# Reordering of the pipelined item schedule (first-half list, between-slots and score placement), with the start-up wait for weights split in two

A Trainium2 kernel in raw Bass, reviewed for correctness before it was run.

## The reference

~~~python
import numpy as np
import jax
import jax.numpy as jnp
def _softmax(x, axis=-1):
    return jax.nn.softmax(x, axis=axis)
def _gelu(x):
    return jax.nn.gelu(x, approximate=True)
def _silu(x):
    return jax.nn.silu(x)
def _sigmoid(x):
    return jax.nn.sigmoid(x)
def _layernorm(x, axis=-1, eps=1e-05):
    m = jnp.mean(x, axis=axis, keepdims=True)
    v = jnp.var(x, axis=axis, keepdims=True)
    return (x - m) / jnp.sqrt(v + eps)
def _scatter_add(tgt, idx, src, axis=0):
    return tgt.at[idx].add(src)
def _segment_sum(src, seg, n):
    return jax.ops.segment_sum(src, seg, n)
kernel_name = 'mk_sandwich_d1_jaxref_r4_a15259'
def setup_inputs(seed: int=0):
    np.random.seed(seed)
    _w = jnp.asarray
    def _L0_attn_setup():
        import jax, jax.numpy as jnp
        import numpy as np
        D_MODEL = 256
        NHEAD = 16
        HEAD_DIM = D_MODEL // NHEAD
        def _rope(x, sin, cos):
            half = x.shape[-1] // 2
            x1, x2 = (x[..., :half], x[..., half:])
            rotated = jnp.concatenate([-x2, x1], axis=-1)
            return x * cos + rotated * sin
        key = jax.random.key(seed)
        ks = jax.random.split(key, 9)
        s = 0.02
        x = jax.random.normal(ks[0], (2, 512, D_MODEL), dtype=jnp.float32)
        Wq = jax.random.normal(ks[1], (D_MODEL, D_MODEL), dtype=jnp.float32) * s
        bq = jnp.zeros((D_MODEL,), jnp.float32)
        Wk = jax.random.normal(ks[2], (D_MODEL, D_MODEL), dtype=jnp.float32) * s
        bk = jnp.zeros((D_MODEL,), jnp.float32)
        Wv = jax.random.normal(ks[3], (D_MODEL, D_MODEL), dtype=jnp.float32) * s
        bv = jnp.zeros((D_MODEL,), jnp.float32)
        Wo = jax.random.normal(ks[4], (D_MODEL, D_MODEL), dtype=jnp.float32) * s
        bo = jnp.zeros((D_MODEL,), jnp.float32)
        return {'x': x, 'Wq': Wq, 'bq': bq, 'Wk': Wk, 'bk': bk, 'Wv': Wv, 'bv': bv, 'Wo': Wo, 'bo': bo}
    _L0_attn_in = _L0_attn_setup()
    def _L0_ffn_setup():
        import jax, jax.numpy as jnp
        import numpy as np
        D_MODEL = 256
        H_SHARED = 512
        H_ROUTED = 256
        N_EXPERTS = 8
        TOP_K = 2
        key = jax.random.key(seed)
        ks = jax.random.split(key, 8)
        B, T = (2, 512)
        sc_d = 1.0 / np.sqrt(D_MODEL)
        sc_hs = 1.0 / np.sqrt(H_SHARED)
        sc_hr = 1.0 / np.sqrt(H_ROUTED)
        return {'x': jax.random.normal(ks[0], (B, T, D_MODEL), dtype=jnp.float32), 'router_w': jax.random.normal(ks[1], (N_EXPERTS, D_MODEL), dtype=jnp.float32) * sc_d, 'router_bias': jnp.zeros((N_EXPERTS,), dtype=jnp.float32), 'sw1': jax.random.normal(ks[2], (D_MODEL, H_SHARED), dtype=jnp.float32) * sc_d, 'sw3': jax.random.normal(ks[3], (D_MODEL, H_SHARED), dtype=jnp.float32) * sc_d, 'sw2': jax.random.normal(ks[4], (H_SHARED, D_MODEL), dtype=jnp.float32) * sc_hs, 'ew1': jax.random.normal(ks[5], (N_EXPERTS, D_MODEL, H_ROUTED), dtype=jnp.float32) * sc_d, 'ew2': jax.random.normal(ks[6], (N_EXPERTS, H_ROUTED, D_MODEL), dtype=jnp.float32) * sc_hr}
    _L0_ffn_in = _L0_ffn_setup()
    _d = {'L0_attn_x': _L0_attn_in['x'], 'L0_attn_Wq': _L0_attn_in['Wq'], 'L0_attn_bq': _L0_attn_in['bq'], 'L0_attn_Wk': _L0_attn_in['Wk'], 'L0_attn_bk': _L0_attn_in['bk'], 'L0_attn_Wv': _L0_attn_in['Wv'], 'L0_attn_bv': _L0_attn_in['bv'], 'L0_attn_Wo': _L0_attn_in['Wo'], 'L0_attn_bo': _L0_attn_in['bo'], 'L0_ffn_router_w': _L0_ffn_in['router_w'], 'L0_ffn_router_bias': _L0_ffn_in['router_bias'], 'L0_ffn_sw1': _L0_ffn_in['sw1'], 'L0_ffn_sw3': _L0_ffn_in['sw3'], 'L0_ffn_sw2': _L0_ffn_in['sw2'], 'L0_ffn_ew1': _L0_ffn_in['ew1'], 'L0_ffn_ew2': _L0_ffn_in['ew2']}
    _x0 = _d['L0_attn_x']
    _d['L0_attn_x'] = jax.random.normal(jax.random.fold_in(jax.random.key(seed), 1), (32, 512, 256), dtype=_x0.dtype)
    del _x0
    return _d
def reference(L0_attn_x, L0_attn_Wq, L0_attn_bq, L0_attn_Wk, L0_attn_bk, L0_attn_Wv, L0_attn_bv, L0_attn_Wo, L0_attn_bo, L0_ffn_router_w, L0_ffn_router_bias, L0_ffn_sw1, L0_ffn_sw3, L0_ffn_sw2, L0_ffn_ew1, L0_ffn_ew2):
    def _L0_attn_ref(x, Wq, bq, Wk, bk, Wv, bv, Wo, bo):
        import jax, jax.numpy as jnp
        import numpy as np
        D_MODEL = 256
        NHEAD = 16
        HEAD_DIM = D_MODEL // NHEAD
        def _rope(x, sin, cos):
            half = x.shape[-1] // 2
            x1, x2 = (x[..., :half], x[..., half:])
            rotated = jnp.concatenate([-x2, x1], axis=-1)
            return x * cos + rotated * sin
        B, L, D = x.shape
        H, Dh = (NHEAD, HEAD_DIM)
        q = (x @ Wq.T + bq).reshape(B, L, H, Dh)
        k = (x @ Wk.T + bk).reshape(B, L, H, Dh)
        v = (x @ Wv.T + bv).reshape(B, L, H, Dh)
        inv_freq = 1.0 / 10000.0 ** (jnp.arange(0, Dh, 2, dtype=jnp.float32) / Dh)
        t = jnp.arange(L, dtype=jnp.float32)
        freqs = jnp.einsum('i,j->ij', t, inv_freq)
        emb = jnp.concatenate([freqs, freqs], axis=-1)
        cos = jnp.cos(emb)[None, :, None, :]
        sin = jnp.sin(emb)[None, :, None, :]
        q = _rope(q, sin, cos)
        k = _rope(k, sin, cos)
        scores = jnp.einsum('bqhd,bkhd->bhqk', q, k) / jnp.sqrt(jnp.float32(Dh))
        attn = jax.nn.softmax(scores, axis=-1)
        out = jnp.einsum('bhqk,bkhd->bqhd', attn, v).reshape(B, L, D)
        return out @ Wo.T + bo
    def _L0_ffn_ref(x, router_w, router_bias, sw1, sw3, sw2, ew1, ew2):
        import jax, jax.numpy as jnp
        import numpy as np
        D_MODEL = 256
        H_SHARED = 512
        H_ROUTED = 256
        N_EXPERTS = 8
        TOP_K = 2
        B, T, C = x.shape
        xf = x.reshape(-1, C)
        shared_out = jax.nn.silu(xf @ sw1) * (xf @ sw3) @ sw2
        s = jax.nn.sigmoid((xf @ router_w.T).astype(jnp.float32))
        sel_scores = s + router_bias.astype(jnp.float32)
        _, topk_idx = jax.lax.top_k(sel_scores, TOP_K)
        s_sel = jnp.take_along_axis(s, topk_idx, axis=1)
        denom = s_sel.sum(axis=1, keepdims=True)
        gates = jnp.where(denom > 1e-09, s_sel / (denom + 1e-09), 1.0 / TOP_K).astype(x.dtype)
        one_hot = jax.nn.one_hot(topk_idx, N_EXPERTS, dtype=x.dtype)
        comb = jnp.einsum('nke,nk->ne', one_hot, gates)
        h = jax.nn.gelu(jnp.einsum('nd,edh->neh', xf, ew1), approximate=False)
        y = jnp.einsum('neh,ehd->ned', h, ew2)
        routed_out = jnp.einsum('ned,ne->nd', y, comb)
        return (shared_out + routed_out).reshape(B, T, C)
    x = L0_attn_x
    x = x + _layernorm(_L0_attn_ref(_layernorm(x, axis=-1), L0_attn_Wq, L0_attn_bq, L0_attn_Wk, L0_attn_bk, L0_attn_Wv, L0_attn_bv, L0_attn_Wo, L0_attn_bo), axis=-1)
    x = x + _layernorm(_L0_ffn_ref(_layernorm(x, axis=-1), L0_ffn_router_w, L0_ffn_router_bias, L0_ffn_sw1, L0_ffn_sw3, L0_ffn_sw2, L0_ffn_ew1, L0_ffn_ew2), axis=-1)
    return x
_drawn_inputs = setup_inputs
def setup_inputs(seed=0):
    import zlib
    import numpy as np
    out = dict(_drawn_inputs(seed))
    spreads = {'L0_attn_bq': (0.0, 0.7),
     'L0_attn_bk': (0.0, 0.8),
     'L0_attn_bv': (0.0, 0.1),
     'L0_attn_bo': (0.0, 0.1),
     'L0_ffn_router_bias': (0.0, 0.1)}
    factors = {'L0_attn_Wq': 3.175, 'L0_attn_Wk': 3.162}
    for name, (base, spread) in spreads.items():
        noise = np.random.default_rng([zlib.crc32(name.encode()), seed]).standard_normal(out[name].shape)
        drawn = base * np.exp(spread * noise) if base else spread * noise
        out[name] = jnp.asarray(drawn.astype(out[name].dtype))
    for name, factor in factors.items():
        out[name] = (out[name] * factor).astype(out[name].dtype)
    return out
~~~

## The kernel before

This version passed the check below.

Parts that the change does not touch are left out, as marked.

~~~python
import concourse.bass as bass
from concourse import mybir
from contextlib import ExitStack
F32 = mybir.dt.float32
F16 = mybir.dt.float16
U32 = mybir.dt.uint32
ACT = mybir.ActivationFunctionType
ALU = mybir.AluOpType
AX = mybir.AxisListType
NB, L, D = 32, 512, 256
H, DH = 16, 16
HS, HR, NE = 512, 256, 8
P = 128
NT = L // P
KT = D // P
MS = HS // P
MR = HR // P
EPS = 1e-5
WS = 64.0
SM = float(DH) ** -0.5
QK0 = 0
WV0 = QK0 + KT * 2 * D
WO0 = WV0 + KT * D
SA0 = WO0 + KT * D
SB0 = SA0 + KT * HS
SD0 = SB0 + KT * HS
EU0 = SD0 + MS * D
ED0 = EU0 + NE * KT * HR
RW0 = ED0 + NE * MR * D
WCOLS = RW0 + KT * NE
NCH = 7
CH = WCOLS // NCH
assert CH * NCH == WCOLS and CH <= 4 * L
NS = H * 2
NQ = 16
KR = 66
FIRST_HALF = (
    ["V0", "V1", "OT3", "D2", "AT0", "AT1", "D3", "WO0", "WO1", "LNO1", "D4", "D5", "LNO2", "D6", "D7", "LNC1",
     "D8", "D9", "LNC2", "D10", "D11", "XT0", "XT1"]
    + [f"D{n}" for n in range(12, 16)] + ["LNF1", "U0", "U1", "LNF2"] + [f"U{n}" for n in range(2, 14)]
    + ["LNA1", "U14", "MT", "U15", "LNA2"] + [f"S{n}" for n in range(2 * MS)]
)
BETWEEN = {1: ["XA0"], 2: ["XA1"], 3: ["RT"], 4: ["Q0"], 5: ["GATE"], 6: ["OT0"], 7: ["Q1"], 8: ["DS0"], 9: ["Q2"],
           10: ["OT1"], 11: ["DS1"], 12: ["Q3"], 13: ["D0"], 14: ["OT2"], 15: ["D1"]}
EARLY = ("DS0", "DS1", "D0", "D1")
SCORES_AT = "21101000110000000000000001110010122222212221000000000000"
def stage_of(item):
    if item[:2] in ("OT",):
        return "c" if item == "OT3" else "b"
    if item[0] == "V" or item == "MT":
        return "b"
    if item in EARLY:
        return "c"
    if item[0] == "D" or item[:3] == "LNF":
        return "d"
    if item[:2] == "XA" or item[0] == "Q" or item[:3] == "LNA":
        return "a"
    return "c"
SHIFT = {"a": 1, "b": 0, "c": -1, "d": -2}
USES_BANK = ("OT", "V", "DS", "AT", "D", "WO", "XT", "U", "S", "MT", "XA", "RT", "Q")
def uses_bank(item):
    return not item.startswith("LN") and item != "GATE"
def first_half():
    done = 0
    for n, item in enumerate(FIRST_HALF):
        upto = done + int(SCORES_AT[n])
        yield range(done, upto), item
        done = upto
    assert done == NS
class Step:
    def __init__(self, i, at, base, per):
        self.i, self.at, self.base, self.per = i, at, base, per
        self.has = {s: 0 <= at + SHIFT[s] < NB for s in SHIFT}
        self.plan, self.used = {}, [0, 0, 0]
        order = [x for _, x in first_half()] + [x for n in range(NQ) for x in BETWEEN.get(n, [])]
        n = 0
        for item in order:
            if uses_bank(item) and self.has[stage_of(item)]:
                self.plan[item] = (n % 3, self.used[n % 3])
                self.used[n % 3] += 1
                n += 1
    def count(self, stage, per, c):
        return self.i * per + (SHIFT[stage] * per + c)
    def first(self, stage):
        return self.at + SHIFT[stage] == 0
    def bank(self, item):
        return self.plan[item][0]
    def nth(self, item):
        bank, nth = self.plan[item]
        n = self.base[bank] + nth + 1
        return n if self.per is None else self.i * self.per[bank] + (n - self.at * self.per[bank])
    def refills(self, item):
        return self.base[self.plan[item][0]] + self.plan[item][1] > 0
def steps():
    base, out = [0, 0, 0], []
    for at in range(-1, NB + 2):
        s = Step(at, at, list(base), None)
        out.append(s)
        base = [b + u for b, u in zip(base, s.used)]
    return out
LOOP = (2, NB - 2)
def walk(eng, body):
    every = steps()
    for s in every:
        if s.at < LOOP[0] or s.at > LOOP[1]:
            body(s)
        elif s.at == LOOP[0]:
            with eng.Fori(LOOP[0], LOOP[1] + 1) as i:
                body(Step(i, s.at, s.base, list(s.used)))
def block_program(nc, x, wall, bqk, rows, tabs, iota, ident, zeros, out):
    ctx = ExitStack()
    with ctx:
        def sb(name, shape, dt):
            return ctx.enter_context(nc.sbuf_tensor(name, shape, dt))
        def sem(name):
            return ctx.enter_context(nc.semaphore(name))
        w_hi = sb("w_hi", [P, WCOLS], F16)
        w_lo = sb("w_lo", [P, WCOLS], F16)
        ident32 = sb("ident32", [P, P], F32)
        ident16 = sb("ident16", [P, P], F16)
        bqk_sb = sb("bqk_sb", [P, 4], F32)
        rows_sb = sb("rows_sb", [P, 2 * D + NE], F32)
        tabs_sb = sb("tabs_sb", [P, 2, L], F32)
        iota_sb = sb("iota_sb", [P, NE], F32)
        minus_half = sb("minus_half", [P, NT], F32)
        bv_b, bo_b, rb_b = rows_sb[:, 0:D], rows_sb[:, D:2 * D], rows_sb[:, 2 * D:]
        xin = sb("xin", [P, NT, D], F32)
        xnT_h = sb("xnT_h", [P, KT, L], F16)
        xnT_l = sb("xnT_l", [P, KT, L], F16)
        rope = sb("rope", [P, 2, L], F32)
        hid = rope
        rot_h = sb("rot_h", [P, 2, 2, L], F16)
        rot_l = sb("rot_l", [P, 2, 2, L], F16)
        qS = sb("qS", [P, H, L], F16)
        kS = sb("kS", [P, H, L], F16)
        vaug = sb("vaug", [P, NT, H, 32], F32)
        negm = sb("negm", [P, NT, H], F32)
        mcols = sb("mcols", [P, NT, 2 * H], F16)
        mrows = sb("mrows", [2 * H, L], F16)
        probs = sb("probs", [P, 2, 4, L], F32)
        oT = sb("oT", [P, 2, L], F32)
        recip = sb("recip", [P, 4, NT * 4], F32)
        tok = sb("tok", [P, NT, D], F32)
        cT_h = sb("cT_h", [P, KT, L], F16)
        cT_l = sb("cT_l", [P, KT, L], F16)
        x1 = sb("x1", [P, NT, D], F32)
        x1old = sb("x1old", [P, NT, D], F32)
        eh_h = sb("eh_h", [P, NE * MR, L], F16)
        eh_l = sb("eh_l", [P, NE * MR, L], F16)
        sh_h = sb("sh_h", [P, MS, L], F16)
        sh_l = sb("sh_l", [P, MS, L], F16)
        y = sb("y", [P, NT, D], F32)
        st6 = sb("st6", [P, 4, NT, 6], F32)
        mv = sb("mv", [P, 4, NT, 2], F32)
        veps = sb("veps", [P, 4, NT], F32)
        rstd = sb("rstd", [P, 4, NT], F32)
        negmean = sb("negmean", [P, 4, NT], F32)
        shift = sb("shift", [P, 4, NT], F32)
        carry = sb("carry", [P, 8], F32)
        gexp = sb("gexp", [P, NT, NE], F32)
        gs = sb("gs", [P, NT, NE], F32)
        gsel = sb("gsel", [P, NT, NE], F32)
        gtop = sb("gtop", [P, NT, NE], F32)
        gidx = sb("gidx", [P, NT, NE], U32)
        gidf = sb("gidf", [P, NT, 2], F32)
        gone = sb("gone", [P, 2, NT, NE], F32)
        gmask = sb("gmask", [P, NT, NE], F32)
        gss = sb("gss", [P, NT, NE], F32)
        gden = sb("gden", [P, 4, NT], F32)
        gtmp = sb("gtmp", [P, 2, NT, NE], F32)
        comb = sb("comb", [P, NT, NE], F32)
        psum = ctx.enter_context(nc.psum_tensor("psum", [P, 8 * L], F32))
        def pair(n):
            return psum[:, (n % 2) * 2 * L:(n % 2 + 1) * 2 * L]
        pv = psum[:, 4 * L:5 * L]
        def bank(n):
            return psum[:, (5 + n) * L:(6 + n) * L]
        w_loaded = [sem("w_loaded0"), sem("w_loaded1")]
        c_loaded = sem("c_loaded")
        c_made = sem("c_made")
        p_made = sem("p_made")
        w_hi_made = sem("w_hi_made")
        w_lo_made = sem("w_lo_made")
        x_loaded = sem("x_loaded")
        xres_loaded = sem("xres_loaded")
        x1_kept = sem("x1_kept")
        rep_done = [sem("rep_done0"), sem("rep_done1")]
        m_loaded = sem("m_loaded")
        stored = sem("stored")
        filled = [sem(f"filled{b}") for b in range(3)]
        emptied = [sem(f"emptied{b}") for b in range(3)]
        scores_full = sem("scores_full")
        scores_max = sem("scores_max")
        scoresT_full = sem("scoresT_full")
        exp_done = sem("exp_done")
        pv_done = sem("pv_done")
        oT_ready = sem("oT_ready")
        m_split = sem("m_split")
        xT_hi = sem("xT_hi")
        cT_hi = sem("cT_hi")
        rope_sum = sem("rope_sum")
        rope_hi = sem("rope_hi")
        rope_lo = sem("rope_lo")
        sh_hi = sem("sh_hi")
        h_lo = sem("h_lo")
        recip_ready = sem("recip_ready")
# ... lines 207 to 212 left out
        A_, O_, C_, F_ = range(4)
        REP = 9 * 16
        NLN = 2 * NT + 2
        GST = 25
        block = ctx.enter_context(nc.Block())
        @block.sync
        def _(sp):
            for c in range(NCH):
                if c >= 2:
                    sp.wait_ge(w_lo_made, c - 1)
                sp.dma_start(probs[:, c % 2, :, :].rearrange("p a b -> p (a b)")[:, 0:CH],
                             wall[:, c * CH:(c + 1) * CH]).then_inc(w_loaded[c % 2], 16)
                if c == 1:
                    for dst, src in ((ident32[:, :], ident), (bqk_sb[:, :], bqk), (rows_sb[:, :], rows),
# ... lines 227 to 232 left out
            def body(s):
# ... lines 234 to 244 left out
                    sp.dma_start(x1old[:, :, :], x1[:, :, :]).then_inc(x1_kept, 16)
                if s.has["b"]:
                    src = seq(x, s, "b")
                    if not s.first("b"):
                        sp.wait_ge(x1_kept, s.count("b", 16, 0))
                    sp.dma_start(x1[:, :, :], src).then_inc(xres_loaded, 16)
                    sp.wait_ge(emptied[s.bank("MT")], s.nth("MT"))
                    for r in range(2):
                        sp.dma_start(qS[64 + r:65 + r, :, :], mrows[H * r:H * (r + 1), :]).then_inc(m_loaded, 16)
                if s.has["a"]:
                    for half in range(2):
                        hs = slice(8 * half, 8 * half + 8)
                        if s.has["b"]:
                            sp.wait_ge(scoresT_full, s.count("b", 2 * NQ, NQ * (half + 1)))
                        sp.dma_start(qS[64:66, hs, :], zeros).then_inc(rep_done[half], 16)
                        sp.wait_ge(rope_lo, s.count("a", 4, 2 * half + 2))
                        for r in range(4):
                            sp.dma_start(qS[DH * r:DH * (r + 1), hs, :],
                                         (rot_h, rot_l, rot_h, rot_l)[r][:, 0, half, :]).then_inc(rep_done[half], 16)
                            sp.dma_start(kS[DH * r:DH * (r + 1), hs, :],
                                         (rot_h, rot_h, rot_l, rot_l)[r][:, 1, half, :]).then_inc(rep_done[half], 16)
            walk(sp, body)
            sp.wait_ge(stored, 16 * NB)
        @block.tensor
        def _(pe):
            mm = nc.tensor.matmul
            def three(dst, terms):
                n = 3 * len(terms)
                k = 0
                for lh, ll, rh, rl in terms:
                    for a, b in ((lh, rh), (lh, rl), (ll, rh)):
                        last = mm(dst, a, b, start=(k == 0), stop=(k == n - 1))
                        k += 1
                return last
            def claim(s, item):
                if s.refills(item):
                    pe.wait_ge(emptied[s.bank(item)], s.nth(item) - 1)
                return bank(s.bank(item)), filled[s.bank(item)]
            def features(s, item, w0, width, kts, xh, xl):
                dst, sig = claim(s, item)
                three(dst, [(w_hi[:, w0 + kt * width:w0 + kt * width + P], w_lo[:, w0 + kt * width:w0 + kt * width + P],
                             xh[:, kt, :], xl[:, kt, :]) for kt in range(kts)]).then_inc(sig, 1)
            def tokens(s, item, tp, w0, kts, xh, xl, k0=0):
                dst, sig = claim(s, item)
                for u in range(2):
                    t = 2 * tp + u
                    last = three(dst[:, u * D:(u + 1) * D],
                                 [(xh[:, k0 + k, t * P:(t + 1) * P], xl[:, k0 + k, t * P:(t + 1) * P],
                                   w_hi[:, w0 + k * D:w0 + (k + 1) * D], w_lo[:, w0 + k * D:w0 + (k + 1) * D])
                                  for k in range(kts)])
                last.then_inc(sig, 1)
            def turned(s, item, src):
                dst, sig = claim(s, item)
                for t in range(NT):
                    last = nc.tensor.transpose(dst[:, t * P:(t + 1) * P], src(t), ident32[:, :])
                last.then_inc(sig, 1)
            def scores(s, n):
                h = n // 2
                if n % 16 == 0:
                    pe.wait_ge(rep_done[n // 16], s.count("b", REP, REP))
                if n >= 2:
                    pe.wait_ge(scores_max, s.count("b", NS, n - 1))
                elif not s.first("b"):
                    pe.wait_ge(exp_done, s.count("b", NS, n - 1))
                for u in range(2):
                    q0 = (2 * (n % 2) + u) * P
                    last = mm(pair(n)[:, u * L:(u + 1) * L], qS[0:KR, h, q0:q0 + P], kS[0:KR, h, :],
                              start=True, stop=True)
                last.then_inc(scores_full, 1)
            def scoresT(s, n, p):
                g, kt = n // 4, n % 4
                m = 2 * n + p
                if m == 0:
                    pe.wait_ge(m_loaded, s.count("b", 32, 32))
                if m < 2:
                    pe.wait_ge(scores_max, s.count("b", NS, NS - 1 + m))
                else:
                    pe.wait_ge(exp_done, s.count("b", NS, m - 1))
                for u in range(2):
                    h = 4 * g + 2 * p + u
                    last = mm(pair(m)[:, u * L:(u + 1) * L], kS[0:KR, h, kt * P:(kt + 1) * P], qS[0:KR, h, :],
                              start=True, stop=True)
                last.then_inc(scoresT_full, 1)
            def weighted(s, n):
                g, kt = n // 4, n % 4
                if n == 0:
                    pe.wait_ge(emptied[s.bank("V1")], s.nth("V1"))
                if kt == 0 and not (g == 0 and s.first("b")):
                    pe.wait_ge(oT_ready, s.count("b", 4, g))
                pe.wait_ge(exp_done, s.count("b", NS, 2 * n + 2))
                for j in range(4):
                    last = mm(pv[32 * j:32 * j + 32, :], vaug[:, kt, 4 * g + j, :], probs[:, n % 2, j, :],
                              start=(kt == 0), stop=(kt == 3))
                last.then_inc(pv_done, 1)
            def item_pe(s, item):
                if item[:2] == "OT":
                    g = int(item[2:])
                    pe.wait_ge(oT_ready, s.count(stage_of(item), 4, g + 1))
                    turned(s, item, lambda t: oT[:, g % 2, t * P:(t + 1) * P])
                elif item[:2] == "AT":
                    kt = int(item[2:])
                    pe.wait_ge(emptied[s.bank("OT3")], s.nth("OT3"))
                    turned(s, item, lambda t: tok[:, t, kt * P:(kt + 1) * P])
                elif item[:2] == "XT":
                    kt = int(item[2:])
                    pe.wait_ge(applied[C_], s.count("c", NT, NT))
                    turned(s, item, lambda t: tok[:, t, kt * P:(kt + 1) * P])
                elif item[:2] == "XA":
                    kt = int(item[2:])
                    pe.wait_ge(applied[A_], s.count("a", NT, NT))
                    turned(s, item, lambda t: xin[:, t, kt * P:(kt + 1) * P])
                elif item[0] == "V":
                    tokens(s, item, int(item[1:]), WV0, KT, xnT_h, xnT_l)
                elif item[:2] == "WO":
                    for kt in range(KT):
                        pe.wait_ge(emptied[s.bank(f"AT{kt}")], s.nth(f"AT{kt}"))
                    tokens(s, item, int(item[2:]), WO0, KT, cT_h, cT_l)
                elif item[:2] == "DS":
                    pe.wait_ge(h_lo, s.count("c", NE * MR + MS, NE * MR + MS))
                    tokens(s, item, int(item[2:]), SD0, MS, sh_h, sh_l)
                elif item[0] == "D":
                    e, tp = divmod(int(item[1:]), 2)
                    tokens(s, item, tp, ED0 + e * MR * D, MR, eh_h, eh_l, MR * e)
                elif item[0] == "U":
                    e, m = divmod(int(item[1:]), MR)
                    if item == "U0":
                        for kt in range(KT):
                            pe.wait_ge(emptied[s.bank(f"XT{kt}")], s.nth(f"XT{kt}"))
                    features(s, item, EU0 + e * KT * HR + m * P, HR, KT, cT_h, cT_l)
                elif item[0] == "S":
                    m, ab = divmod(int(item[1:]), 2)
                    features(s, item, (SA0, SB0)[ab] + m * P, HS, KT, cT_h, cT_l)
                elif item[0] == "Q":
                    n = int(item[1:])
                    half, w = divmod(n, 2)
                    if n == 0:
                        for kt in range(KT):
                            pe.wait_ge(emptied[s.bank(f"XA{kt}")], s.nth(f"XA{kt}"))
                    features(s, item, QK0 + w * D + half * P, 2 * D, KT, xnT_h, xnT_l)
                elif item == "RT":
                    dst, sig = claim(s, item)
                    for t in range(NT):
                        ts = slice(t * P, (t + 1) * P)
                        k = 0
                        for kt in range(KT):
                            rw = slice(RW0 + kt * NE, RW0 + (kt + 1) * NE)
                            for a, b in ((cT_h, w_hi), (cT_h, w_lo), (cT_l, w_hi), (cT_l, w_lo)):
                                last = mm(dst[:, t * NE:(t + 1) * NE], a[:, kt, ts], b[:, rw],
                                          start=(k == 0), stop=(k == 4 * KT - 1))
                                k += 1
                    last.then_inc(sig, 1)
                elif item == "MT":
                    dst, sig = claim(s, item)
                    pe.wait_ge(m_split, s.count("b", 2, 2))
                    half = dst[:, 0:L // 2].bitcast(F16)
                    for t in range(NT):
                        last = nc.tensor.transpose(half[0:2 * H, t * P:(t + 1) * P], mcols[:, t, :], ident16[:, :])
                    last.then_inc(sig, 1)
            pe.wait_ge(c_made, 2)
            pe.wait_ge(p_made, 3)
            pe.wait_ge(w_lo_made, NCH)
            def body(s):
                for tiles, item in first_half():
                    if s.has["b"]:
                        for n in tiles:
                            scores(s, n)
                    if s.has[stage_of(item)]:
                        item_pe(s, item)
                for n in range(NQ):
                    if s.has["b"]:
                        for p in range(2):
                            scoresT(s, n, p)
                        if n >= 1:
                            weighted(s, n - 1)
                    for item in BETWEEN.get(n, []):
                        if s.has[stage_of(item)]:
                            item_pe(s, item)
                if s.has["b"]:
                    weighted(s, NQ - 1)
            walk(pe, body)
        @block.scalar
        def _(act):
            A = nc.scalar.activation
            def item_act(s, item):
                if item in ("LNO2", "LNC2", "LNF2"):
                    k = "AOCF".index(item[2])
                    dst, src = {"O": (tok, tok), "C": (tok, x1), "F": (y, y)}[item[2]]
                    act.wait_ge(rstd_ready[k], s.count(stage_of(item), 2, 2))
                    for t in range(NT):
                        A(dst[:, t, :], src[:, t, :], ACT.Identity, scale=rstd[:, k, t:t + 1],
                          bias=shift[:, k, t:t + 1]).then_inc(applied[k], 1)
                if item[:2] in ("AT", "XT", "XA"):
                    kt = int(item[2:])
                    act.wait_ge(filled[s.bank(item)], s.nth(item))
                    src = bank(s.bank(item))
                    if item[:2] == "XA":
                        if s.has["b"]:
                            act.wait_ge(emptied[s.bank("V1")], s.nth("V1"))
                        A(xnT_h[:, kt, :], src, ACT.Identity).then_inc(xT_hi, 1)
                    else:
                        if item[:2] == "XT":
                            act.wait_ge(emptied[s.bank("WO1")], s.nth("WO1"))
                        A(cT_h[:, kt, :], src, ACT.Identity).then_inc(cT_hi, 1)
                elif item[:2] == "DS":
                    tp = int(item[2:])
                    act.wait_ge(filled[s.bank(item)], s.nth(item))
                    src = bank(s.bank(item))
                    if not s.first("c"):
                        act.wait_ge(stored, s.count("c", 16, 0))
                    A(y[:, 2 * tp:2 * tp + 2, :].rearrange("p a b -> p (a b)"), src, ACT.Identity,
                      scale=1.0 / WS).then_inc(emptied[s.bank(item)], 1)
                elif item[0] == "U":
                    n = int(item[1:])
                    act.wait_ge(filled[s.bank(item)], s.nth(item))
                    src = bank(s.bank(item))
                    if n >= 2 or not s.first("c"):
                        act.wait_ge(h_lo, s.count("c", NE * MR + MS, n - 1))
                    if n == 0:
                        act.wait_ge(rope_lo, s.count("b", 4, 4) if s.has["b"] else 4 * NB)
                    A(hid[:, n % 2, :], src, ACT.Gelu, scale=1.0 / WS)
                    A(eh_h[:, n, :], src, ACT.Gelu, scale=1.0 / WS).then_inc(emptied[s.bank(item)], 1)
                elif item[0] == "S":
                    m, ab = divmod(int(item[1:]), 2)
                    if ab == 0:
                        act.wait_ge(filled[s.bank(item)], s.nth(item))
                        src = bank(s.bank(item))
                        act.wait_ge(h_lo, s.count("c", NE * MR + MS, NE * MR + m - 1))
                        A(hid[:, m % 2, :], src, ACT.Silu, scale=1.0 / WS).then_inc(emptied[s.bank(item)], 1)
                elif item == "RT":
                    act.wait_ge(filled[s.bank(item)], s.nth(item))
                    src = bank(s.bank(item))
                    if not s.first("c"):
                        act.wait_ge(gate_step, s.count("c", GST, 0))
                    A(gexp[:, :, :].rearrange("p a b -> p (a b)"), src[:, 0:NT * NE], ACT.Exp,
                      scale=-1.0 / WS).then_inc(emptied[s.bank(item)], 1)
            def exps(s, n, p):
                m = 2 * n + p
                act.wait_ge(scoresT_full, s.count("b", NS, m + 1))
                if p == 0 and (n >= 2 or not s.first("b")):
                    act.wait_ge(pv_done, s.count("b", NQ, n - 1))
                A(probs[:, n % 2, 2 * p:2 * p + 2, :].rearrange("p a b -> p (a b)"), pair(m), ACT.Exp,
                  scale=SM).then_inc(exp_done, 1)
            def group_out(s, g):
                act.wait_ge(pv_done, s.count("b", NQ, 4 * g + 4))
                if g >= 2:
                    act.wait_ge(emptied[s.bank(f"OT{g - 2}")], s.nth(f"OT{g - 2}"))
                elif g == 1 and s.has["c"]:
                    act.wait_ge(emptied[s.bank("OT3")], s.nth("OT3"))
                A(oT[:, g % 2, :], pv, ACT.Identity).then_inc(oT_ready, 1)
            for c in range(NCH):
                act.wait_ge(w_loaded[c % 2], 16 * (c // 2 + 1))
                A(w_hi[:, c * CH:(c + 1) * CH], probs[:, c % 2, :, :].rearrange("p a b -> p (a b)")[:, 0:CH],
                  ACT.Identity, scale=WS).then_inc(w_hi_made, 1)
            def body(s):
                for _, item in first_half():
                    if s.has[stage_of(item)]:
                        item_act(s, item)
                for n in range(NQ):
                    if s.has["b"]:
                        for p in range(2):
                            exps(s, n, p)
                        if n >= 4 and n % 4 == 0:
                            group_out(s, n // 4 - 1)
                    for item in BETWEEN.get(n, []):
                        if s.has[stage_of(item)]:
                            item_act(s, item)
                if s.has["b"]:
                    group_out(s, 3)
            walk(act, body)
        @block.gpsimd
        def _(pool):
            TT = nc.gpsimd.tensor_tensor
            def flat(a):
                return a[:, :, :].rearrange("p a b -> p (a b)")
            nc.gpsimd.memset(vaug[:, :, :, :], 1.0).then_inc(p_made, 1)
            pool.wait_ge(p_made, 1)
            nc.gpsimd.memset(kS[64:66, :, :], 1.0).then_inc(p_made, 1)
            pool.wait_ge(p_made, 2)
            nc.gpsimd.memset(minus_half[:, :], -0.5).then_inc(p_made, 1)
            pool.wait_ge(p_made, 3)
            def item_pool(s, item):
                if item[:2] == "LN" and item[3] == "1":
                    k = "AOCF".index(item[2])
                    pool.wait_ge(ln_step[k], s.count(stage_of(item), NLN, NLN))
                    TT(rstd[:, k, :], veps[:, k, :], minus_half[:, :], ALU.pow).then_inc(rstd_ready[k], 1)
                    pool.wait_ge(rstd_ready[k], s.count(stage_of(item), 2, 1))
                    TT(shift[:, k, :], negmean[:, k, :], rstd[:, k, :], ALU.mult).then_inc(rstd_ready[k], 1)
                elif item == "LNO2":
                    pool.wait_ge(applied[O_], s.count("c", NT, NT))
                    pool.wait_ge(xres_loaded, s.count("c", 16, 16))
                    TT(flat(x1), flat(x1), flat(tok), ALU.add).then_inc(x1_ready, 1)
                elif item == "LNF2":
                    pool.wait_ge(applied[F_], s.count("d", NT, NT))
                    pool.wait_ge(x1_kept, s.count("d", 16, 16))
                    TT(flat(y), flat(y), flat(x1old), ALU.add).then_inc(y_ready, 1)
                elif item[0] == "U":
                    n = int(item[1:])
                    pool.wait_ge(emptied[s.bank(item)], s.nth(item))
                    TT(eh_l[:, n, :], hid[:, n % 2, :], eh_h[:, n, :], ALU.subtract).then_inc(h_lo, 1)
                elif item[0] == "S" and int(item[1:]) % 2:
                    m = int(item[1:]) // 2
                    pool.wait_ge(sh_hi, s.count("c", MS, m + 1))
                    TT(sh_l[:, m, :], hid[:, m % 2, :], sh_h[:, m, :], ALU.subtract).then_inc(h_lo, 1)
            def body(s):
                for _, item in first_half():
                    if s.has[stage_of(item)]:
                        item_pool(s, item)
                for n in range(NQ):
                    for item in BETWEEN.get(n, []):
                        if s.has[stage_of(item)]:
                            item_pool(s, item)
            walk(pool, body)
        @block.vector
        def _(dve):
            V = nc.vector
            def norm_stats(s, k, src):
                st = "acc d".replace(" ", "")[k]
                c = lambda n: s.count(st, NLN, n)
                for t in range(NT):
                    V.bn_stats(st6[:, k, t, :], src[:, t, :]).then_inc(ln_step[k], 1)
                dve.wait_ge(ln_step[k], c(NT))
                V.memset(carry[:, k:k + 1], 0.0)
                for t in range(NT):
# ... lines 568 to 577 left out
            def gates(s):
# ... lines 579 to 619 left out
                step(V.tensor_tensor(comb[:, :, :], gtmp[:, 0, :, :], gtmp[:, 1, :, :], ALU.add))
                assert k[0] == GST, k[0]
            def item_dve(s, item):
                if uses_bank(item):
                    done = emptied[s.bank(item)]
                if item[:2] == "OT":
                    g = int(item[2:])
                    dve.wait_ge(filled[s.bank(item)], s.nth(item))
                    src = bank(s.bank(item))
                    if item == "OT0" and s.has["c"]:
                        dve.wait_ge(emptied[s.bank("XT1")], s.nth("XT1"))
                    stage = stage_of(item)
                    v = src.rearrange("p (a c) -> p a c", c=32)
# ... lines 633 to 660 left out
                elif item[:2] == "WO":
# ... lines 662 to 667 left out
                    last.then_inc(done, 1)
                elif item == "LNO1":
                    for tp in range(2):
                        dve.wait_ge(emptied[s.bank(f"WO{tp}")], s.nth(f"WO{tp}"))
                    norm_stats(s, O_, tok)
                elif item == "LNC1":
                    dve.wait_ge(x1_ready, s.count("c", 1, 1))
                    norm_stats(s, C_, x1)
                elif item[:2] == "DS":
                    pass
                elif item[0] == "D":
# ... lines 679 to 689 left out
                    last.then_inc(done, 1)
                elif item == "LNF1":
                    for n in (14, 15):
                        dve.wait_ge(emptied[s.bank(f"D{n}")], s.nth(f"D{n}"))
                    norm_stats(s, F_, y)
                elif item == "LNA1":
                    dve.wait_ge(x_loaded, s.count("a", 16, 16))
                    norm_stats(s, A_, xin)
                elif item == "LNA2":
                    norm_apply(s, A_, xin, xin)
                elif item[0] == "S" and int(item[1:]) % 2:
# ... lines 701 to 708 left out
                elif item[0] == "Q":
# ... lines 710 to 713 left out
                    if n == 0 and s.has["c"]:
                        dve.wait_ge(h_lo, s.count("c", NE * MR + MS, NE * MR + MS))
                    if n > 0 or not s.first("a"):
                        dve.wait_ge(rope_lo, s.count("a", 4, n))
# ... lines 718 to 732 left out
                    V.tensor_tensor(rot_l[:, w, half, :], rope[:, 0, :], rot_h[:, w, half, :],
                                    ALU.subtract).then_inc(rope_lo, 1)
                elif item == "GATE":
                    dve.wait_ge(emptied[s.bank("RT")], s.nth("RT"))
                    gates(s)
                elif item == "MT":
                    dve.wait_ge(scores_max, s.count("b", NS, NS))
                    V.tensor_copy(mcols[:, :, 0:H], negm[:, :, :]).then_inc(m_split, 1)
# ... lines 741 to 759 left out
            dve.wait_ge(p_made, 3)
            for c in range(NCH):
                dve.wait_ge(w_hi_made, c + 1)
                cols = slice(c * CH, (c + 1) * CH)
                V.scalar_tensor_tensor(w_lo[:, cols], probs[:, c % 2, :, :].rearrange("p a b -> p (a b)")[:, 0:CH],
                                       WS, w_hi[:, cols], ALU.mult, ALU.subtract).then_inc(w_lo_made, 1)
            def body(s):
                for tiles, item in first_half():
# ... lines 768 to 772 left out
                for n in range(NQ):
                    for item in BETWEEN.get(n, []):
                        if s.has[stage_of(item)]:
                            item_dve(s, item)
            walk(dve, body)
_PARAMS = ["x", "wall", "bqk", "rows", "tabs", "iota", "ident", "zeros"]
def kernel(L0_attn_x, L0_attn_Wq, L0_attn_bq, L0_attn_Wk, L0_attn_bk, L0_attn_Wv, L0_attn_bv, L0_attn_Wo, L0_attn_bo,
# ... lines 780 to 809 left out
    args = [nc.dram_tensor(f"{k}_dram", arrays[k].shape, mb.dt.from_np(arrays[k].dtype), kind="ExternalInput").ap()
            for k in _PARAMS]
    args.append(nc.dram_tensor("out_dram", (NB, L, D), mb.dt.float32, kind="ExternalOutput").ap())
# ... lines 813 to 816 left out
~~~

## The change

The change re-times the four-stage software pipeline so that the tensor engine idles less. The expert-down matmuls around the layer-norm steps are rearranged, the router matmul RT moves up next to the expert-up work, and several second-half items (XA0, XA1, Q0, GATE, DS0, DS1, D0, D1) move to earlier slots. The 32 score tiles are redistributed over the new 57-item list. The tensor engine's own weight wait before the first Q/K projection now asks only for chunk 0 to be split, and its explicit wait for all seven chunks comes only at step 0.

~~~diff
--- before.py
+++ after.py
@@ -34,17 +34,17 @@
 NS = H * 2
 NQ = 16
 KR = 66
 FIRST_HALF = (
-    ["V0", "V1", "OT3", "D2", "AT0", "AT1", "D3", "WO0", "WO1", "LNO1", "D4", "D5", "LNO2", "D6", "D7", "LNC1",
-     "D8", "D9", "LNC2", "D10", "D11", "XT0", "XT1"]
-    + [f"D{n}" for n in range(12, 16)] + ["LNF1", "U0", "U1", "LNF2"] + [f"U{n}" for n in range(2, 14)]
-    + ["LNA1", "U14", "MT", "U15", "LNA2"] + [f"S{n}" for n in range(2 * MS)]
+    ["V0", "V1", "OT3", "D2", "D3", "AT0", "AT1", "D4", "D5", "WO0", "WO1", "D6", "LNO1", "LNO2", "D7", "D8", "D9",
+     "D10", "LNC1", "LNC2", "D11", "D12", "XT0", "XT1", "D13", "D14", "D15", "RT", "LNF1", "U0", "U1", "LNF2"]
+    + [f"U{n}" for n in range(2, 15)]
+    + ["LNA1", "U15", "S0", "S1", "MT", "S2", "LNA2", "S3"] + [f"S{n}" for n in range(4, 2 * MS)]
 )
-BETWEEN = {1: ["XA0"], 2: ["XA1"], 3: ["RT"], 4: ["Q0"], 5: ["GATE"], 6: ["OT0"], 7: ["Q1"], 8: ["DS0"], 9: ["Q2"],
-           10: ["OT1"], 11: ["DS1"], 12: ["Q3"], 13: ["D0"], 14: ["OT2"], 15: ["D1"]}
+BETWEEN = {0: ["XA0", "XA1"], 3: ["Q0"], 4: ["GATE"], 5: ["DS0"], 6: ["OT0"], 7: ["Q1"], 8: ["DS1"], 9: ["Q2"],
+           10: ["OT1"], 11: ["D0"], 12: ["Q3"], 13: ["D1"], 14: ["OT2"]}
 EARLY = ("DS0", "DS1", "D0", "D1")
-SCORES_AT = "21101000110000000000000001110010122222212221000000000000"
+SCORES_AT = "211011000101100000000000000100010222221222220000000000000"
 def stage_of(item):
     if item[:2] in ("OT",):
         return "c" if item == "OT3" else "b"
     if item[0] == "V" or item == "MT":
@@ -401,10 +401,13 @@
                         last = nc.tensor.transpose(half[0:2 * H, t * P:(t + 1) * P], mcols[:, t, :], ident16[:, :])
                     last.then_inc(sig, 1)
             pe.wait_ge(c_made, 2)
             pe.wait_ge(p_made, 3)
-            pe.wait_ge(w_lo_made, NCH)
+            pe.wait_ge(w_lo_made, 1)
+            assert WV0 <= CH
             def body(s):
+                if s.at == 0:
+                    pe.wait_ge(w_lo_made, NCH)
                 for tiles, item in first_half():
                     if s.has["b"]:
                         for n in tiles:
                             scores(s, n)
~~~

## The check

The check is the build for the chip, then a run in the instruction-level simulator with its race detector on. The run must end, and the outputs must be finite and agree with the reference within bounds. The ways it can end:

A. it passes
B. a data race: two accesses to the same memory (SBUF, PSUM or DRAM) that nothing orders, a PSUM bank conflict among them
C. a semaphore race: a wait that different increments can meet, or an increment or clear that is not ordered with a wait and can change what the wait sees
D. deadlock or hang: instructions wait on each other for ever, whether the build finds the cycle, the simulator stops, or the run times out
E. NaN or inf turns up in an output or on the way
F. wrong values: finite, but they differ from the reference by more than the check allows
G. a read of memory that was never written or still holds another tile's data, or an access out of bounds
H. the build refuses the kernel: no space, an operand or instruction that the hardware rules do not allow, or a check of the builder such as low-precision accumulation
I. the chip stops the program with an error

## The review, before the run

**Weights.** `WV0` is 1024 and `CH` is 13328/7 = 1904, so the Q/K columns lie in chunk 0. Step -1 runs only stage a (XA, Q, LNA), so `pe.wait_ge(w_lo_made, 1)` covers its reads. DVE makes `w_lo` after `w_hi_made`, so both halves are ordered. Step 0 is unrolled before the loop (`LOOP = (2, NB - 2)`), so the `NCH` wait runs before V0. Safe.

**Schedule counts.** The new list has 57 items. The score digits must total 32 for `assert done == NS`: 11 up to LNF2, then 21 over U3 to U13. All scores therefore precede MT at index 49. Safe.

**Deadlock.** PE, ACT and Pool walk the same order, and the visible DVE code does too. Every item waits on itself or on earlier items. OT0/OT1/OT2 at slots 6/10/14 follow `group_out` at 4/8/12. Group 2 needs OT0 (6 < 12) and group 3 needs OT1 (slot 10). GATE at 4 follows RT, D0/D1 follow DS0/DS1, and DS0 waits for `h_lo`. No cycle found.

**Shared buffers.**
- `hid`: S0 waits for `h_lo` 15 and S2 for 16, the two last U users. U and S keep their order. Safe.
- `eh_h`/`eh_l`: D15 still precedes U0 on PE. Safe.
- `tok`: AT waits for OT3, WO for AT, and OT0 for XT1. Safe.
- `gexp`: RT's Exp waits for `gate_step` of earlier sequences. Safe.
- `xnT`: XA in slot 0 still waits for V1. Safe.
- `y`: DS waits for `stored`. Safe.

**`cT_h`/`cT_l` and RT: the place that deserves the least trust.** ACT writes `cT_h` and DVE writes `cT_l` for XT0/XT1, and `emptied` of those items announces both. The only explicit PE wait for this is under `if item == "U0":`. RT reads `cT_h[:, kt, ts]` and `cT_l`, but its branch contains only `claim(s, item)`. In the old order RT came after every U and S and so inherited U0's wait. Now RT comes before U0.

In a full step the bank rotation hides this:

| Item | XT0 | XT1 | D13 | D14 | D15 | RT |
|---|---|---|---|---|---|---|
| Bank | 0 | 1 | 2 | 0 | 1 | 2 |

D14's claim waits for XT0 to be emptied and D15's for XT1, both before RT. Steps 2 to 32 are covered this way.

Step 1 is different. Stage c is present (sequence 0) but stage d is not (`at + SHIFT["d"]` = -1), so D2 to D15 vanish. The plan becomes:

| Item | V0 | V1 | OT3 | AT0 | AT1 | WO0 | WO1 | XT0 | XT1 | RT |
|---|---|---|---|---|---|---|---|---|---|---|
| Bank | 0 | 1 | 2 | 0 | 1 | 2 | 0 | 1 | 2 | 0 |

RT's claim waits only for WO1 to leave bank 0, which happened long before. The single score tile placed at RT is n = 9. It waits for `scores_max` 8, whose maxima are all scheduled by index 12, well before XT at 22 and 23. Nothing else makes PE wait.

PE therefore runs the XT1 transposes and goes straight to the router matmuls. Meanwhile ACT is still doing `A(cT_h[:, kt, :], src, ACT.Identity)` and DVE its low-part subtract. RT's reads and those writes are unordered. The engines run independently unless a semaphore ties them (Trainium Architecture — The Big Picture), so this is a true race.

The bytes were written earlier in step 1 by AT0/AT1, so the read is neither NaN nor uninitialised. RT would see the attention output instead of the normalised token, giving wrong gates for sequence 0. The race detector should report the access before any output comparison. Waiting on `emptied` of XT0 and XT1 in the RT branch would close it.

**Semaphore races.** Each bank's `emptied` increments stay serialised by claim and `filled`, including RT in bank 0. Safe.

**Numerics.** The arithmetic is unchanged.

Chances: A 5%, B 87%, C 1%, D 2%, E 0.5%, F 2.5%, G 0.5%, H 1%, I 0.5%.

Forecast: B

## The result

The version failed with a data race.

~~~text
RaceCondition: Single-core race (core 0)
WRITE(cT_h) without proper synchronization with prior op READ(cT_h) which is PE instruction #386, but this WRITE is only synchronized with PE instructions through #378.
Prior Instruction I-778 :  PE Matmult out=[dt.float32@psum_set+2560:[[4096, 128], [1, 8]]] in=[dt.float16@w_lo_set+13312:[[13328, 128], [1, 8]], dt.float16@cT_h_set:[[1024, 128], [1, 128]]] start_tensor_calc=False stop_tensor_calc=False tile_size=(128, 128) tile_position=(0, 0) 
Current Instruction I-4130 : ACT Activation wait:S[emptied0]>=9 out=[dt.float16@cT_h_set:[[1024, 128], [1, 512]]] in=[dt.float32@psum_set+3072:[[4096, 128], [1, 512]], 0, 1, 0] func=ActivationFunctionType.Identity  update:S[cT_hi]++1
~~~

## The repair

A later version passed the same check. Against the failing version:

~~~diff
--- before.py
+++ after.py
@@ -361,33 +361,32 @@
                     tokens(s, item, int(item[2:]), WO0, KT, cT_h, cT_l)
                 elif item[:2] == "DS":
                     pe.wait_ge(h_lo, s.count("c", NE * MR + MS, NE * MR + MS))
                     tokens(s, item, int(item[2:]), SD0, MS, sh_h, sh_l)
                 elif item[0] == "D":
                     e, tp = divmod(int(item[1:]), 2)
                     tokens(s, item, tp, ED0 + e * MR * D, MR, eh_h, eh_l, MR * e)
                 elif item[0] == "U":
                     e, m = divmod(int(item[1:]), MR)
-                    if item == "U0":
-                        for kt in range(KT):
-                            pe.wait_ge(emptied[s.bank(f"XT{kt}")], s.nth(f"XT{kt}"))
                     features(s, item, EU0 + e * KT * HR + m * P, HR, KT, cT_h, cT_l)
                 elif item[0] == "S":
                     m, ab = divmod(int(item[1:]), 2)
                     features(s, item, (SA0, SB0)[ab] + m * P, HS, KT, cT_h, cT_l)
                 elif item[0] == "Q":
                     n = int(item[1:])
                     half, w = divmod(n, 2)
                     if n == 0:
                         for kt in range(KT):
                             pe.wait_ge(emptied[s.bank(f"XA{kt}")], s.nth(f"XA{kt}"))
                     features(s, item, QK0 + w * D + half * P, 2 * D, KT, xnT_h, xnT_l)
                 elif item == "RT":
+                    for kt in range(KT):
+                        pe.wait_ge(emptied[s.bank(f"XT{kt}")], s.nth(f"XT{kt}"))
                     dst, sig = claim(s, item)
                     for t in range(NT):
                         ts = slice(t * P, (t + 1) * P)
                         k = 0
                         for kt in range(KT):
                             rw = slice(RW0 + kt * NE, RW0 + (kt + 1) * NE)
                             for a, b in ((cT_h, w_hi), (cT_h, w_lo), (cT_l, w_hi), (cT_l, w_lo)):
                                 last = mm(dst[:, t * NE:(t + 1) * NE], a[:, kt, ts], b[:, rw],
                                           start=(k == 0), stop=(k == 4 * KT - 1))
@@ -441,18 +440,20 @@
                     act.wait_ge(filled[s.bank(item)], s.nth(item))
                     src = bank(s.bank(item))
                     if item[:2] == "XA":
                         if s.has["b"]:
                             act.wait_ge(emptied[s.bank("V1")], s.nth("V1"))
                         A(xnT_h[:, kt, :], src, ACT.Identity).then_inc(xT_hi, 1)
                     else:
                         if item[:2] == "XT":
                             act.wait_ge(emptied[s.bank("WO1")], s.nth("WO1"))
+                        elif not s.first("c"):
+                            act.wait_ge(h_lo, s.count("c", NE * MR + MS, 0))
                         A(cT_h[:, kt, :], src, ACT.Identity).then_inc(cT_hi, 1)
                 elif item[:2] == "DS":
                     tp = int(item[2:])
                     act.wait_ge(filled[s.bank(item)], s.nth(item))
                     src = bank(s.bank(item))
                     if not s.first("c"):
                         act.wait_ge(stored, s.count("c", 16, 0))
                     A(y[:, 2 * tp:2 * tp + 2, :].rearrange("p a b -> p (a b)"), src, ACT.Identity,
                       scale=1.0 / WS).then_inc(emptied[s.bank(item)], 1)
~~~

## Which parts matter

Each of these was run through the same check:

- only the part of the repair at lines 370 to 372 (from `if item == "U0":`) of the failing version: failed with a data race, as before
- only the part of the repair at lines 385 to 385 (from `dst, sig = claim(s, item)`) of the failing version: passed the check
- only the part of the repair at lines 450 to 450 (from `A(cT_h[:, kt, :], src, ACT.Identity).then_inc(cT_hi, 1)`) of the failing version: failed with a data race, as before

## Why

**The cause.** The list change moves `RT` from slot 3 of `BETWEEN`, after every U and S item, to a place before `U0`. RT's matmuls read `cT_h` and `cT_l`, but its branch on the tensor engine holds only `dst, sig = claim(s, item)`. The wait for the XT0 and XT1 data still sits under `if item == "U0":`, which PE now reaches later. RT used to inherit that wait through program order and no longer does.

**Why only step 1.** In step 1, `at + SHIFT["c"]` is 0 and `at + SHIFT["d"]` is -1. RT runs for sequence 0, and D2 to D15 are absent.

Step -1 uses six bank slots (XA0, XA1, Q0 to Q3). Step 0 uses twelve (V0, V1, MT, XA0, XA1, Q0 to Q3, OT0 to OT2). The base for step 1 is therefore 6 per bank, and the plan is:

| Item | V0 | V1 | OT3 | AT0 | AT1 | WO0 | WO1 | XT0 | XT1 | RT |
|---|---|---|---|---|---|---|---|---|---|---|
| Bank | 0 | 1 | 2 | 0 | 1 | 2 | 0 | 1 | 2 | 0 |
| nth | 7 | 7 | 7 | 8 | 8 | 8 | 9 | 9 | 9 | 10 |

RT's claim waits for `emptied[0]` to reach 10 - 1 = 9, which is WO1 leaving bank 0. ACT's XT0 copy waits for the same value through `act.wait_ge(emptied[s.bank("WO1")], s.nth("WO1"))`. Both sides meet the same condition, so it puts neither after the other. From step 2 to step 32, D14 and D15 stand between XT1 and RT, and their claims wait for XT0 and XT1 to be emptied.

**The message.**
- The write is `ACT Activation wait:S[emptied0]>=9`, reading `psum_set+3072`, which is `bank(1)`, into `cT_h` at offset 0. That is XT0 in the table.
- The read writes `psum_set+2560`, which is `bank(0)`, from `w_lo_set+13312`, which is `RW0`. That is RT's second matmul for t = 0, kt = 0, namely `(cT_h, w_lo)`.
- The write is ordered after PE only through #378, and the read is #386. Four XT1 transposes, two matmuls of score tile 9 and two RT matmuls make that distance of eight, with #378 as XT0's last transpose.

The tool lists the read as the prior operation, so it came before the write. The bytes there were those AT0 had left in step 1. The read was neither unwritten nor out of bounds.

**The repair.** The added loop in the RT branch waits on `emptied` of XT0 and XT1 before the first router matmul. This part alone passed. It cures the fault: it is the same wait U0 used for the same two buffers, and it makes RT read the new contents.

Removing U0's wait alone failed as before. With the RT wait in place that wait is redundant, because RT precedes U0 on PE. The `elif not s.first("c"):` wait on `h_lo` in ACT alone also failed, and the check passes without it. AT's copy already waits for `filled`, whose transposes follow the previous step's RT, U and S in PE order.

**Not settled.** The tool names one pair only. By the same reasoning XT1's half of `cT_h`, and `cT_l`, were open too, but the DVE writer's lines are left out. No run shows whether the gates of sequence 0 would have moved the output past its bounds.

## On a chip

It would do harm on a chip when PE gets to RT before ACT has finished XT0's copy: the router would multiply old or half-replaced `cT_h`, giving wrong gates for sequence 0, and nothing in the kernel would report it. This rests on the code, which has no semaphore between the two, and on the Trainium skill's "Trainium Architecture — The Big Picture", which says engines run in parallel and are tied only by semaphores. No chip run is shown.

## The review in hindsight

The review was right in letter, cause and step. The deciding move was to ask where RT's operands were waited for. It found the only such wait under `if item == "U0":`, and saw that the new list places RT earlier.

It then did not stop at the full step, where the rotation through D14 and D15 covers the gap. It rebuilt the plan for step 1, where stage d is missing, and found RT in bank 0 with only WO1 to wait for. The message confirms this: the RT output is at `psum_set+2560` and the XT0 source at `psum_set+3072`.

The cure it named, waiting on `emptied` of XT0 and XT1 in the RT branch, is the part of the repair that passed alone. No real flaw shows. It could have added that RT's claim and ACT's XT0 copy both wait for `emptied[0]` at 9, so that shared wait puts neither after the other.

## What to carry to other kernels

When an item moves earlier in an engine's program order, list each buffer it reads and find the line that waits for that buffer's writer; a wait held by another item protects it only while that item comes first. A claim on an output bank does not by itself order the inputs. In a software pipeline, redo the bank assignment for the fill and drain steps, because absent stages can remove the items whose waits gave accidental cover.
